# A change to a kernel

A Trainium2 kernel in raw Bass. Each change is traced through the code before it is run; then its result is given, and at the end why.

## The inputs

From the reference program:

~~~python
kernel_name = 'mk_flamingo_gated_d1_seqx_r8_4ade9b'
~~~

The reference program's inputs, by name, type and shape:

~~~text
x: float32 [64, 128, 128]
ctx_768: float32 [64, 77, 96]
mask_BxS2_bf1: bool [64, 77]
g_xattn: float32 [1]
g_ffn: float32 [1]
L0_xattn_Wq: float32 [128, 128]
L0_xattn_Wk: float32 [96, 128]
L0_xattn_Wv: float32 [96, 128]
L0_xattn_Wo: float32 [128, 128]
L0_ffn_Wg: float32 [128, 8]
L0_ffn_W11: float32 [8, 128, 256]
L0_ffn_W12: float32 [8, 128, 256]
L0_ffn_W2: float32 [8, 256, 128]
~~~

## The kernel

This version passes the check below. Parts that the changes do not touch are left out, as marked.

~~~python
from contextlib import ExitStack
import concourse.bass as bass
from concourse import mybir
P = 128
ALU = mybir.AluOpType
ACT = mybir.ActivationFunctionType
F32 = mybir.dt.float32
F32R = mybir.dt.float32r
BF16 = mybir.dt.bfloat16
U8 = mybir.dt.uint8
AX_X = mybir.AxisListType.X
HEADS = 16
TOPK = 2
U32 = mybir.dt.uint32
I32 = mybir.dt.int32
HD = 8
GROUPS = 4
HPG = HEADS // GROUPS
KA = 64
UNROLL = 4
LN_EPS = 1e-5
GATE_EPS = 1e-8
HIGH = 0xFFFFF000
MASKED = 3.3895313892515355e38
def flamingo_block(nc, x, ctx_in, mask, g_xattn, g_ffn, wq, wk, wv, wo, wg, w11, w12, w2, out):
    NB, T, D = x.shape
    C = ctx_in.shape[1]
    M = mask.shape[1]
    E, _, I = w11.shape
    KB = M - KA
    HPC = 8
    RB = HPC * KB
    NC_A = HEADS // 2
    NC_B = HEADS // HPC
    SW = HPG * M
    VW = HD + 1
    IC = I // P
    NTOK = NB * T
    TILES_PAD = E
    TILES = TOPK * NTOK // P + E
    SCALE = float(HD) ** -0.5
    assert T == P and D == P and HEADS * HD == D and RB <= P and SW <= 512
    with ExitStack() as es:
        def sb(name, shape, dt=F32):
            return es.enter_context(nc.sbuf_tensor(name, shape, dt))
        def sem(name):
            return es.enter_context(nc.semaphore(name))
        x_all = sb("x_all", [P, NB, D])
# ... lines 49 to 58 left out
        SLOTS = NTOK + P
        ROW = D + 4
        expert_in = nc.dram_tensor("expert_in", [E * SLOTS + TILES_PAD * P, ROW], F32, kind="Internal")
        expert_out = nc.dram_tensor("expert_out", [TOPK * NTOK, D], F32, kind="Internal")
        pay = sb("pay", [P, UNROLL, TOPK, ROW])
        PADDING = 1 << 20
# ... lines 65 to 72 left out
        PACK_BITS = (E * SLOTS).bit_length()
        PACK = 1 << PACK_BITS
        tile_f = sb("tile_f", [P, TILES])
        tile_i = sb("tile_i", [P, 4, TILES], I32)
        TAB_TAIL, TAB_TILES = 1, 13
# ... lines 78 to 88 left out
        YR = 4
        CB = 4
# ... lines 91 to 110 left out
        rden = sb("rden", [P, 2, HEADS])
        onorm = sb("onorm", [P, 2, HEADS, HD])
        bnst = sb("bnst", [P, 2, 2, 6])
# ... lines 114 to 119 left out
        lrt = sb("lrt", [P, 2, 3, E])
        m8 = sb("m8", [P, 2, E])
        ix8 = sb("ix8", [P, 2, E], U32)
# ... lines 123 to 130 left out
        s_x = [sem(f"s_x{i}") for i in range(6)]
# ... lines 132 to 150 left out
        pb_done = sem("pb_done")
# ... lines 152 to 157 left out
        pv_done = sem("pv_done")
        wo_done = sem("wo_done")
        rden_done = sem("rden_done")
        onorm_done = sem("onorm_done")
        wo_taken = sem("wo_taken")
        x1_done = sem("x1_done")
        m8_kept = sem("m8_kept")
        max8_done = sem("max8_done")
        ix8_done = sem("ix8_done")
        pick_done = sem("pick_done")
        row8_done = sem("row8_done")
        prow_done = sem("prow_done")
        next_done = sem("next_done")
        dest_done = sem("dest_done")
# ... lines 172 to 195 left out
        s_scaled = sem("s_scaled")
        bn1_done = sem("bn1_done")
        bn2_done = sem("bn2_done")
        mv_done = sem("mv_done")
        var_done = sem("var_done")
# ... lines 201 to 210 left out
        class Plan:
            def __init__(self, total, unroll, first, loop0, loop1, last):
                assert first % unroll == 0 and loop0 % unroll == 0 and loop1 % unroll == 0
                self.total, self.unroll, self.first, self.loop0, self.loop1, self.last = total, unroll, first, loop0, loop1, last
        class Step:
            def __init__(self, plan, j, off, looped):
                self.plan, self.j, self.off, self.looped = plan, j, off, looped
            def has(self, lag):
                return self.looped or 0 <= self.plan.unroll * self.j + self.off + lag < self.plan.total
            def at(self, n):
                return not self.looped and self.plan.unroll * self.j + self.off == n
            def n(self, k):
                return self.j * self.plan.unroll + (self.off + k)
            def par(self, lag):
                return (self.off + lag) % 2
            def slot(self, lag, ring=4):
                return (self.off + lag) % ring
            def turn(self, lag, ring=4):
                return self.j * (self.plan.unroll // ring) + (self.off + lag) // ring
        def run(eng, plan, step, before_loop=lambda: None, turn=lambda j, looped: None):
            u = plan.unroll
            for s in range(plan.first, plan.loop0):
# ... lines 233 to 247 left out
        LAGS = {
            sc_done: (0,), max_done: (0,), sub_done: (0,), exp_done: (-1,), vkq_done: (2,), vkq_copied: (2,),
            pa_done: (-1,), pb_done: (-1,), pc_done: (-1, -2), pa_copied: (-1,), pb_copied: (-1,), pc_copied: (-1, -2),
            xt_done: (3, -4), xt_copied: (3, -4), pv_done: (-1,), wo_done: (-2, -6), rden_done: (-2,), onorm_done: (-2,),
            x1_done: (-3,), wo_taken: (4, -7), bn1_done: (4,), bn2_done: (-3,), mv_done: (4, -3), var_done: (4, -3), shift_done: (4, -3),
            rstd_done: (4, -3), xn1_done: (3,), xn2_done: (-4,), pay_done: (-5,), max8_done: (-6,), ix8_done: (-6,),
            m8_kept: (-6,), pick_done: (-6,), row8_done: (-7,), prow_done: (-7,), next_done: (-7,), dest_done: (-8,),
            tok_done: (-8,), high_done: (2,), qh_done: (1,), low_done: (2,), kh_done: (2,), kl_done: (1,), vbd_done: (1,),
            xe_done: (2,), xe_copied: (2,), h_done: (0,), silu_done: (0,), f_done: (0,), w1_copied: (2,),
            y_done: (-2,), y_copied: (-2,), to_done: (-2,),
        }
        def need(eng, s, signal, step=0):
            first, last = max(LAGS[signal]), min(LAGS[signal])
            if s.looped:
                eng.wait_ge(signal, s.n(step + first + 1))
                return
            count = min(s.n(step) + first + 1, s.plan.total + first - last)
            if count > 0:
                eng.wait_ge(signal, count)
        def batch(t, s, lag):
            return t[:, bass.ds(s.n(lag), 1)] if s.looped else t[:, s.n(lag):s.n(lag) + 1]
        def rows(t, s, lag):
            return batch(t, s, lag).rearrange("p a d -> p (a d)")
        XC = [0, 2, 6, LOOP0 + 4, 29, 46, NB]
        XN = len(XC) - 1
        MASKS_FIRST = 8
        EARLY, VALUES, ROUTING = 5, 4, 8
        def spread_keys(eng, s, lag, part):
            k = s.par(lag)
            return eng.tensor_tensor(out=kbd[:, k, part, :, :], in0=(kq_high, kq_low)[part][:, k, 0:M].unsqueeze(1).to_broadcast([P, HEADS, M]),
                                     in1=khead[:, :].unsqueeze(2).to_broadcast([P, HEADS, M]), op=ALU.mult)
        with ExitStack() as ps_es:
            def pb(name, shape, dt=F32):
                return ps_es.enter_context(nc.psum_tensor(name, shape, dt))
            ps_s = pb("ps_s", [P, GROUPS, 512])
            ps_ao = pb("ps_ao", [P, 512])
            ps_bw = pb("ps_bw", [P, 512])
            ps_c = pb("ps_c", [P, 512])
# ... lines 286 to 288 left out
            def _(sp):
                def load_x(k):
                    sp.dma_start(x_all[:, XC[k]:XC[k + 1], :],
                                 x[XC[k]:XC[k + 1], :, :].rearrange("b t d -> t b d")).then_inc(s_x[k], 16)
                load_x(0)
                for dst, src in ((wv_s[0:C, :], wv), (wk_s[0:C, :], wk), (wq_s[:, :], wq)):
# ... lines 295 to 308 left out
                _, ends = nc.values_load_multi_w_load_instructions(
                    eint[0:1, 0, :], engines=[mybir.EngineType.SP], min_val=0, max_val=E * SLOTS - P,
                    skip_runtime_bounds_check_because="an expert has at most NTOK rows of its NTOK + P")
                for row in ends:
                    sp.dma_start(expert_in[bass.ds(row, P), :], padrow[:, :]).then_inc(s_tail, 16)
                sp.wait_ge(s_tail, (TILES_PAD + E) * 16)
            @block.gpsimd
            def _(pool):
# ... lines 317 to 322 left out
                pool.affine_select(out=band[:, :], in_=band[:, :], compare_op=ALU.is_ge, fill=0.0,
                                   base=0, pattern=[[-HD, HEADS]], channel_multiplier=1).then_inc(const_early, 1)
                pool.wait_ge(const_early, 4)
                pool.affine_select(out=band[:, :], in_=band[:, :], compare_op=ALU.is_ge, fill=0.0,
                                   base=HD - 1, pattern=[[HD, HEADS]], channel_multiplier=-1).then_inc(const_early, 1)
                pool.wait_ge(const_early, EARLY)
                def constants_of_values():
# ... lines 330 to 334 left out
                    pool.affine_select(out=v[:, :, 0], in_=v[:, :, 0], compare_op=ALU.is_ge, fill=0.0,
                                       base=KA - 1, pattern=[[0, HEADS // 2]], channel_multiplier=-1)
                    pool.affine_select(out=v[:, :, 1], in_=v[:, :, 1], compare_op=ALU.is_ge, fill=0.0,
                                       base=-KA, pattern=[[0, HEADS // 2]], channel_multiplier=1)
                    w = vhead[:, 1, :].rearrange("p (a b) -> p a b", b=HPC)
                    pool.affine_select(out=w, in_=w, compare_op=ALU.is_ge, fill=0.0,
# ... lines 341 to 345 left out
                    for r in range(UNROLL):
                        pool.tensor_copy(out=vbd[:, r, :, :, HD], in_=vhead[:, :, :])
                def constants_of_routing():
                    pool.memset(ustri[:, :], 1.0).then_inc(const_pool, 1)
# ... lines 350 to 372 left out
                def step(s):
                    if s.at(-3):
                        constants_of_values()
                        pool.wait_ge(const_dve, 2)
                    if s.at(1):
                        constants_of_routing()
                    if s.has(1):
# ... lines 380 to 382 left out
                    if s.has(1):
                        need(pool, s, vkq_copied, -1)
                        need(pool, s, pv_done, -2)
                        src = vkq[:, s.par(1), 0:2 * D].rearrange("p (c h d) -> p (c h) d", c=2, d=HD)
                        pool.tensor_tensor(out=vbd[:, s.slot(1), :, :, 0:HD].rearrange("p c h d -> p (c h) d"), in0=src,
                                           in1=vhead[:, :, :].rearrange("p c h -> p (c h)").unsqueeze(2).to_broadcast([P, 2 * HEADS, HD]),
                                           op=ALU.mult).then_inc(vbd_done, 1)
                    if s.has(4) or s.has(-3):
                        k = s.slot(0)
                        need(pool, s, var_done)
                        pool.tensor_tensor(out=rstd[:, k, :], in0=vare[:, k, :], in1=neg_half[:, :],
                                           op=ALU.pow).then_inc(rstd_done, 1)
                        need(pool, s, rstd_done)
                        pool.tensor_tensor(out=shift[:, k, :], in0=neg_mean[:, k, :], in1=rstd[:, k, :], op=ALU.mult).then_inc(shift_done, 1)
                    if s.has(-7):
                        k = s.par(-7)
                        need(pool, s, wo_taken)
                        need(pool, s, next_done, -1)
                        pool.tensor_tensor(out=row8[:, k, :], in0=lrt[:, s.par(0), 1, :], in1=nextrow[:, :], op=ALU.add).then_inc(row8_done, 1)
                        need(pool, s, row8_done)
                        pool.tensor_tensor(out=prow[:, k, :, :], in0=pick[:, k, :, :],
                                           in1=row8[:, k, :].unsqueeze(1).to_broadcast([P, TOPK, E]), op=ALU.mult).then_inc(prow_done, 1)
                        need(pool, s, prow_done)
                    if s.has(-8):
                        need(pool, s, pay_done, -3)
# ... lines 408 to 411 left out
                    if s.has(-7):
                        pool.tensor_tensor(out=nextrow[:, :], in0=nextrow[:, :], in1=lrt[:, s.par(0), 2, :], op=ALU.add).then_inc(next_done, 1)
                    if s.has(-8):
                        for c in range(TOPK):
# ... lines 416 to 422 left out
            def _(act):
                def load_ctx(s, lag):
                    k = s.slot(lag)
                    src = ctx_in[bass.ds(s.n(lag), 1), :, :].rearrange("a c m -> (a c) m") if s.looped else ctx_in[s.n(lag), :, :]
                    act.dma_start(ctxT[:, k, :], src).then_inc(s_ctx[k], 16)
                for b in range(FIRST + 6):
                    load_ctx(Step(attend, 0, b, False), 0)
                act.dma_start(mask_u8[:, :], mask.rearrange("b m -> (b m)").unsqueeze(0).to_broadcast([P, NB * M])).then_inc(s_mask, 16)
                act.dma_start(gains[:, 0:1], g_xattn.unsqueeze(0).to_broadcast([P, 1])).then_inc(s_g, 16)
                act.dma_start(gains[:, 1:2], g_ffn.unsqueeze(0).to_broadcast([P, 1])).then_inc(s_g, 16)
                def step(s):
                    if s.at(-1):
                        act.wait_ge(s_g, 32)
                        act.activation(gains[:, :], gains[:, :], ACT.Tanh).then_inc(const_act, 1)
                    if s.has(-4):
# ... lines 438 to 440 left out
                        k = s.slot(-1)
                        act.activation(xn2[:, s.par(-4), :], rows(x_all, s, -4), ACT.Identity, bias=shift[:, k, 1:2],
                                       scale=rstd[:, k, 1:2]).then_inc(xn2_done, 1)
                    if s.has(3):
                        need(act, s, shift_done, -1)
                        need(act, s, xt_done, -2)
                        k = s.slot(-1)
                        act.activation(xn1[:, s.par(3), :], rows(x_all, s, 3), ACT.Identity, bias=shift[:, k, 0:1],
                                       scale=rstd[:, k, 0:1]).then_inc(xn1_done, 1)
                    if s.has(-1):
# ... lines 451 to 457 left out
                    if s.has(-1):
                        need(act, s, pa_done)
                        act.activation(probT[:, 0:512], ps_ao[:, :], ACT.Copy).then_inc(pa_copied, 1)
                        need(act, s, pb_done)
                        act.activation(probT[:, 512:1024], ps_bw[:, :], ACT.Copy).then_inc(pb_copied, 1)
                    if s.has(-1) or s.has(-2):
                        need(act, s, pc_done)
                        act.activation(probT[:, 1024:1408], ps_c[:, 0:384], ACT.Copy).then_inc(pc_copied, 1)
                    if s.has(3) or s.has(-4):
                        need(act, s, xt_done)
                        act.activation(xt[:, s.par(0), :], ps_t[:, 0:2 * P], ACT.Copy).then_inc(xt_copied, 1)
# ... lines 469 to 472 left out
                    if s.has(-5):
                        if s.looped or s.has(-9):
                            act.wait_ge(scat[s.slot(-9)], (s.turn(-9) + 1) * (TOPK * 16))
                        need(act, s, xn2_done, -1)
                        if s.at(5):
                            act.wait_ge(const_pool, ROUTING)
                        act.activation(pay[:, s.slot(-5), :, 0:D], xn2[:, s.par(-5), :].unsqueeze(1).to_broadcast([P, TOPK, D]),
                                       ACT.Copy).then_inc(pay_done, 1)
                    if s.has(-6):
                        need(act, s, max8_done)
                        act.activation(rows(m8_all, s, -6), m8[:, s.par(-6), :], ACT.Copy).then_inc(m8_kept, 1)
                    if s.has(6):
                        need(act, s, vkq_done)
# ... lines 486 to 490 left out
            def _(pe):
                pe.wait_ge(const_early, 4)
                pe.wait_ge(const_dve, 1)
                def step(s):
                    if s.at(-2):
                        pe.wait_ge(s_w, 3 * 16)
                        pe.wait_ge(wk_scaled, 1)
                    if s.at(0):
                        pe.wait_ge(mask_done, 1)
                        pe.wait_ge(s_wo, 2 * 16)
                    if s.at(6):
                        pe.wait_ge(const_pool, ROUTING)
                    if s.at(MASKS_FIRST):
                        pe.wait_ge(mask_done, 2)
                    if s.has(0):
# ... lines 506 to 510 left out
                        need(pe, s, sub_done, -1)
                        bias = mask_b[0:1, bass.ds(s.n(0), 1), :] if s.looped else mask_b[0:1, s.n(0):s.n(1), :]
                        for q_part, k_part in ((0, 0), (0, 1), (1, 0)):
                            for g in range(GROUPS):
                                pe.matmul(ps_s[:, g, 0:SW], (q_high[:, k, :], kq_low[:, k, M:])[q_part],
                                          kbd[:, k, k_part, g * HPG:(g + 1) * HPG, :].rearrange("p h m -> p (h m)"),
                                          start=(q_part == 0 and k_part == 0), stop=False)
                        for g in range(GROUPS):
                            last = pe.matmul(ps_s[:, g, 0:SW], ones_b[0:1, :], bias.to_broadcast([1, HPG, M]), start=False, stop=True)
                        last.then_inc(sc_done, 1)
                    if s.has(2):
# ... lines 522 to 529 left out
                    if s.has(-1):
                        pr = prob[:, s.par(-1), :]
                        need(pe, s, exp_done)
                        need(pe, s, onorm_done)
                        for c in range(NC_A):
                            dst = (ps_ao, ps_bw)[c // 4]
                            if c == 4:
                                need(pe, s, wo_taken)
                            last = pe.transpose(dst[:, (c % 4) * P:(c % 4 + 1) * P], pr[:, c * P:(c + 1) * P], ident[:, :])
                            if c % 4 == 3:
                                last.then_inc((pa_done, pb_done)[c // 4], 1)
                    if s.has(-1) or s.has(-2):
                        need(pe, s, pc_copied, -1)
                        last = None
                        if s.has(-1):
                            for c in range(NC_B):
                                last = pe.transpose(ps_c[0:RB, c * P:(c + 1) * P], pr[:, HEADS * KA + c * RB:HEADS * KA + (c + 1) * RB], ident[:, :])
                        if s.has(-2):
                            need(pe, s, onorm_done)
                            last = pe.transpose(ps_c[:, 2 * P:3 * P],
                                                onorm[:, s.par(-2), :, :].rearrange("p h d -> p (h d)"), ident[:, :])
                        last.then_inc(pc_done, 1)
                    if s.has(3) or s.has(-4):
                        need(pe, s, vkq_copied)
                        need(pe, s, xt_copied, -1)
# ... lines 555 to 561 left out
                    if s.has(-1):
# ... lines 563 to 565 left out
                        for c in range(NC_A):
                            if c == 4:
                                need(pe, s, pb_copied)
                            pe.matmul(ps_ao[:, 2 * c * VW:2 * (c + 1) * VW], probT[:, c * P:(c + 1) * P],
                                      vb[:, 0, 2 * c:2 * c + 2, :].rearrange("p h d -> p (h d)"),
                                      start=(c == 0), stop=False)
                        need(pe, s, pc_copied)
                        for c in range(NC_B):
                            last = pe.matmul(ps_ao[:, c * HPC * VW:(c + 1) * HPC * VW],
                                             probT[0:RB, 1024 + c * P:1024 + (c + 1) * P],
                                             vb[0:RB, 1, c * HPC:(c + 1) * HPC, :].rearrange("p h d -> p (h d)"),
                                             start=False, stop=(c == NC_B - 1))
                        last.then_inc(pv_done, 1)
                    if s.has(-2) or s.has(-6):
                        need(pe, s, pc_copied)
                        need(pe, s, pb_copied)
                        need(pe, s, xt_copied, -1)
                        need(pe, s, wo_taken)
                        if s.has(-2):
                            last = pe.matmul(ps_bw[:, 0:D], probT[:, 1280:1408], wo_s[:, :], start=True, stop=True)
                        if s.has(-5):
                            last = pe.matmul(ps_bw[:, D:D + E], xt[:, 1 - s.par(0), P:2 * P], wg_s[:, :], start=True, stop=True)
                        if s.has(-6):
                            need(pe, s, pick_done)
                            for col, lhs in ((D + E, ustri), (D + 2 * E, ones_b)):
                                for k in range(TOPK):
                                    last = pe.matmul(ps_bw[:, col:col + E], lhs[:, :], pick[:, s.par(-6), k, :],
                                                     start=(k == 0), stop=(k == TOPK - 1))
                        last.then_inc(wo_done, 1)
                run(pe, attend, step)
            @block.vector
            def _(dve):
                dve.memset(ps_t[:, 0:2 * P], 0.0)
                dve.memset(ps_bw[:, D:D + 3 * E], 0.0)
                dve.memset(ps_c[:, 0:3 * P], 0.0)
                dve.memset(mv[:, :, :, :], 1.0).then_inc(const_dve, 1)
                dve.wait_ge(const_early, EARLY)
                dve.tensor_copy(out=khead[:, :], in_=band[:, :]).then_inc(const_dve, 1)
                dve.wait_ge(const_dve, 2)
                dve.wait_ge(s_x[0], 16)
                def make_mask(lo, hi):
                    dve.tensor_scalar(out=mask_b[:, lo:hi, :].rearrange("p b m -> p (b m)"), in0=mask_u8[:, lo * M:hi * M],
                                      scalar1=-1.0, scalar2=MASKED, op0=ALU.add, op1=ALU.mult).then_inc(mask_done, 1)
                def step(s):
                    if s.at(-3):
                        dve.wait_ge(s_w, 3 * 16)
                        dve.tensor_scalar(out=wk_s[0:C, :], in0=wk_s[0:C, :], scalar1=SCALE, scalar2=None,
                                          op0=ALU.mult).then_inc(wk_scaled, 1)
                    if s.at(-2):
                        dve.wait_ge(s_mask, 16)
                        make_mask(0, MASKS_FIRST)
                    if s.at(4):
                        make_mask(MASKS_FIRST, NB)
                    if s.at(3):
                        dve.wait_ge(const_act, 1)
                    if s.at(6):
                        dve.wait_ge(const_pool, ROUTING)
                    if s.has(-2):
                        need(dve, s, pv_done, -1)
                        o = ps_ao[:, 0:HEADS * VW].rearrange("p (h d) -> p h d", d=VW)
                        dve.reciprocal(out=rden[:, s.par(0), :], in_=o[:, :, HD]).then_inc(rden_done, 1)
                        need(dve, s, rden_done)
                        dve.tensor_tensor(out=onorm[:, s.par(-2), :, :], in0=o[:, :, 0:HD],
                                          in1=rden[:, s.par(0), :].unsqueeze(2).to_broadcast([P, HEADS, HD]),
                                          op=ALU.mult).then_inc(onorm_done, 1)
                    if s.has(4):
                        if not s.looped and s.n(4) in XC[1:3]:
                            dve.wait_ge(s_x[XC.index(s.n(4))], 16)
                        dve.bn_stats(out=bnst[:, s.par(0), 0, :], in_=rows(x_all, s, 4)).then_inc(bn1_done, 1)
                    if s.has(-3):
                        need(dve, s, wo_done, -1)
                        dve.scalar_tensor_tensor(out=rows(x_all, s, -3), in0=ps_bw[:, 0:D], scalar=gains[:, 0:1],
                                                 in1=rows(x_all, s, -3), op0=ALU.mult, op1=ALU.add).then_inc(x1_done, 1)
                    need(dve, s, wo_done, -1)
                    need(dve, s, next_done, -2)
                    need(dve, s, x1_done)
                    dve.tensor_copy(out=lrt[:, s.par(0), :, :].rearrange("p a e -> p (a e)"), in_=ps_bw[:, D:D + 3 * E]).then_inc(wo_taken, 1)
                    if s.has(-3):
                        dve.bn_stats(out=bnst[:, s.par(0), 1, :], in_=rows(x_all, s, -3)).then_inc(bn2_done, 1)
                    if s.has(4):
                        need(dve, s, bn1_done)
                    if s.has(-3):
                        need(dve, s, bn2_done)
                    need(dve, s, wo_taken)
                    need(dve, s, m8_kept, -2)
                    if s.has(-8):
                        need(dve, s, prow_done, -1)
                        if s.looped or s.has(-10):
                            dve.wait_ge(scat[s.slot(-10)], (s.turn(-10) + 1) * (TOPK * 16))
                        with nc.allow_low_precision(reason="one term is not zero, a whole number below 2 ** 24"):
                            dve.tensor_reduce(out=dest[:, s.par(-8), :], in_=prow[:, s.par(-8), :, :], axis=AX_X,
                                              op=ALU.add).then_inc(dest_done, 1)
                    if s.has(-6):
                        dve.max(out=m8[:, s.par(-6), :], in_=lrt[:, s.par(0), 0, :]).then_inc(max8_done, 1)
                    if s.has(4):
                        last = dve.bn_aggr(out=mv[:, s.slot(0), 0, :], in_=bnst[:, s.par(0), 0, :])
                    if s.has(-3):
                        last = dve.bn_aggr(out=mv[:, s.slot(0), 1, :], in_=bnst[:, s.par(0), 1, :])
                    if s.has(4) or s.has(-3):
                        last.then_inc(mv_done, 1)
                        need(dve, s, mv_done)
                        k = s.slot(0)
                        dve.tensor_scalar(out=neg_mean[:, k, :], in0=mv[:, k, :, 0], scalar1=-1.0, scalar2=None, op0=ALU.mult)
                        if s.has(-6):
                            need(dve, s, max8_done)
                            need(dve, s, pick_done, -2)
                        dve.tensor_scalar(out=vare[:, k, :], in0=mv[:, k, :, 1], scalar1=LN_EPS, scalar2=None,
                                          op0=ALU.add).then_inc(var_done, 1)
                    if s.has(-6):
                        if not s.has(4) and not s.has(-3):
                            need(dve, s, max8_done)
                            need(dve, s, pick_done, -2)
                        dve.max_index(out=ix8[:, s.par(-6), :], in_max=m8[:, s.par(-6), :], in_values=lrt[:, s.par(0), 0, :]).then_inc(ix8_done, 1)
                    if s.has(-6):
                        need(dve, s, ix8_done)
                        need(dve, s, prow_done, -1)
                        dve.tensor_tensor(out=pick[:, s.par(-6), :, :], in0=iota_e[:, :, :],
                                          in1=ix8[:, s.par(-6), 0:TOPK].unsqueeze(2).to_broadcast([P, TOPK, E]),
                                          op=ALU.is_equal).then_inc(pick_done, 1)
                    if s.has(0):
                        sc = ps_s[:, :, 0:SW].rearrange("p g (h m) -> p g h m", m=M)
                        need(dve, s, sc_done)
                        dve.tensor_reduce(out=smax[:, s.par(0), :].rearrange("p (g h) -> p g h", g=GROUPS), in_=sc, axis=AX_X,
                                          op=ALU.max).then_inc(max_done, 1)
                        need(dve, s, max_done)
                        need(dve, s, pc_done, -1)
                        for lo, hi in ((0, KA), (KA, M)):
                            part = prob[:, s.par(0), HEADS * lo:HEADS * hi].rearrange("p (g h m) -> p g h m", g=GROUPS, h=HPG)
                            top = smax[:, s.par(0), :].rearrange("p (g h) -> p g h", g=GROUPS).unsqueeze(3)
                            last = dve.tensor_tensor(out=part, in0=sc[:, :, :, lo:hi],
                                                     in1=top.to_broadcast([P, GROUPS, HPG, hi - lo]), op=ALU.subtract)
                        last.then_inc(sub_done, 1)
                    if s.has(2):
                        need(dve, s, sc_done)
                        need(dve, s, kl_done, -1)
                        need(dve, s, qh_done, -1)
                        need(dve, s, vkq_copied)
                        k = s.par(2)
                        both = vkq[:, k, 2 * D:2 * D + M + P]
                        dve.tensor_scalar(out=kq_high[:, k, :].bitcast(U32), in0=both.bitcast(U32), scalar1=HIGH, scalar2=None,
                                          op0=ALU.bitwise_and).then_inc(high_done, 1)
                        need(dve, s, high_done)
                        dve.tensor_tensor(out=kq_low[:, k, :], in0=both, in1=kq_high[:, k, :], op=ALU.subtract).then_inc(low_done, 1)
                        spread_keys(dve, s, 2, 0).then_inc(kh_done, 1)
                def all_x():
                    for k in range(3, XN):
                        dve.wait_ge(s_x[k], 16)
                run(dve, attend, step, all_x)
                links = [0]
                def link(ins):
                    links[0] += 1
                    ins.then_inc(s_tab, 1)
                    dve.wait_ge(s_tab, links[0])
                dve.wait_ge(m8_kept, NB)
                dve.tensor_tensor(out=gate_d[:, :, :], in0=m8_all[:, :, :],
                                  in1=m8_all[:, :, 0:1].to_broadcast([P, NB, E]), op=ALU.subtract).then_inc(s_gate_d, 1)
                dve.wait_ge(next_done, NB)
                link(dve.tensor_copy(out=eint[:, 0, :], in_=nextrow[:, :]))
                link(dve.tensor_tensor(out=etab[:, 0, :], in0=nextrow[:, :], in1=eoff[:, :], op=ALU.subtract))
                link(dve.tensor_scalar(out=eint[:, 1, :], in0=etab[:, 0, :], scalar1=float(P - 1), scalar2=None, op0=ALU.add))
                link(dve.tensor_scalar(out=eint[:, 2, :], in0=eint[:, 1, :], scalar1=7, scalar2=None, op0=ALU.arith_shift_right))
                link(dve.tensor_copy(out=etab[:, 1, :], in_=eint[:, 2, :]))
                n_j = etab[:, 1, :].unsqueeze(1).to_broadcast([P, E, E])
                link(dve.tensor_tensor(out=past[:, 0:E, :], in0=n_j, in1=lower[:, :, :], op=ALU.mult))
                dve.tensor_reduce(out=etab[:, 2, :], in_=past[:, 0:E, :], axis=AX_X, op=ALU.add)
                link(dve.tensor_scalar(out=etab[:, 3, :], in0=etab[:, 1, :], scalar1=-float(P), scalar2=float(PACK + SLOTS),
                                       op0=ALU.mult, op1=ALU.add))
                link(dve.tensor_tensor(out=past[:, :, :], in0=iota_t[:, :].unsqueeze(2).to_broadcast([P, TILES, E]),
                                       in1=etab[:, 2, :].unsqueeze(1).to_broadcast([P, TILES, E]), op=ALU.is_ge))
                link(dve.tensor_tensor(out=pastr[:, :, :], in0=past[:, :, :],
                                       in1=etab[:, 3, :].unsqueeze(1).to_broadcast([P, TILES, E]), op=ALU.mult))
                with nc.allow_low_precision(reason="whole numbers below 2 ** 24"):
                    link(dve.tensor_reduce(out=tile_i[:, 2, :], in_=pastr[:, :, :], axis=AX_X, op=ALU.add))
                link(dve.tensor_scalar(out=tile_i[:, 3, :], in0=tile_i[:, 2, :], scalar1=PACK_BITS, scalar2=None, op0=ALU.arith_shift_right))
                dve.tensor_scalar(out=tile_i[:, 0, :], in0=tile_i[:, 3, :], scalar1=float(E - 1), scalar2=None, op0=ALU.min)
                link(dve.scalar_tensor_tensor(out=tile_f[:, :], in0=tile_i[:, 3, :], scalar=-float(PACK), in1=tile_i[:, 2, :],
                                              op0=ALU.mult, op1=ALU.add))
                link(dve.scalar_tensor_tensor(out=tile_i[:, 1, :], in0=iota_t[:, :], scalar=float(P), in1=tile_f[:, :],
                                              op0=ALU.mult, op1=ALU.add))
                assert links[0] == TAB_TILES
        with ExitStack() as ps_es:
            def pb2(name, shape, dt=F32):
                return ps_es.enter_context(nc.psum_tensor(name, shape, dt))
# ... lines 749 to 751 left out
            block = ps_es.enter_context(nc.Block())
            def load_table(engine, values, which, lag, j, looped):
                n0 = j * experts.unroll
                first, last = lag, experts.unroll + lag
                if not looped:
                    first, last = max(first, -n0), min(last, TILES - n0)
                values.clear()
                if last > first:
                    cols = tile_i[0:1, which, bass.ds(n0 + first, last - first)] if looped else tile_i[0:1, which, n0 + first:n0 + last]
                    _, loaded = nc.values_load_multi_w_load_instructions(
                        cols, engines=[engine], min_val=0, max_val=(E - 1, E * SLOTS + (TILES_PAD - 1) * P)[which],
                        skip_runtime_bounds_check_because="the vector engine has clamped the experts, and the rows follow from "
                                                          "counts that add up to the tiles")
                    values.update(zip(range(first, last), loaded))
            @block.sync
            def _(sp):
                row_of = {}
                def step(s):
                    if s.has(3):
                        row = row_of[s.off + 3]
                        need(sp, s, to_done, -3)
                        sp.dma_start(xe[:, s.slot(3, 8), :], expert_in[bass.ds(row, P), :]).then_inc(xe_in[s.slot(3, 8)], 16)
                run(sp, experts, step, turn=lambda j, looped: load_table(mybir.EngineType.SP, row_of, 1, 3, j, looped))
            @block.gpsimd
            def _(pool):
                def step(s):
                    if s.has(-2) or s.has(-3):
                        need(pool, s, to_done, -1)
                    if s.has(-2):
                        need(pool, s, y_copied)
                        pool.tensor_tensor(out=to[:, s.slot(-2), :], in0=xe[:, s.slot(-2, 8), D:D + 1].bitcast(U32), in1=no_row[:, :],
                                           op=ALU.add).then_inc(to_done, 1)
                    if s.has(-3):
                        pool.indirect_dma_start(out=expert_out[:, :], out_offset=bass.IndirectOffsetOnAxis(ap=to[:, s.slot(-3), :], axis=0),
                                                in_=ye[:, s.slot(-3), :], in_offset=None, bounds_check=TOPK * NTOK - 1,
                                                oob_is_err=False).then_inc(y_out[s.slot(-3)], 16)
# ... lines 788 to 791 left out
            def _(act):
                def step(s):
                    if s.has(2):
                        need(act, s, xe_done)
                        act.activation(xeT[:, s.slot(2), :], ps_x[:, s.par(0), 0:P], ACT.Copy).then_inc(xe_copied, 1)
                    if s.has(0):
                        need(act, s, h_done)
                        need(act, s, f_done, -2)
                        act.activation(sg[:, s.par(0), :], ps_h[:, s.slot(0), 0:I], ACT.Silu).then_inc(silu_done, 1)
                run(act, experts, step)
            @block.tensor
            def _(pe):
                pe.wait_ge(s_wffn, (2 + E) * 16)
                expert_of = {}
                def step(s):
# ... lines 807 to 818 left out
                    if s.off == 0:
                        load_table(mybir.EngineType.PE, expert_of, 0, -2, s.j, s.looped)
                    if s.has(-2):
                        e = expert_of[s.off - 2]
# ... lines 823 to 830 left out
            def _(dve):
                gate_links = [0]
                def link(ins):
                    gate_links[0] += 1
                    ins.then_inc(s_gate, 1)
                    dve.wait_ge(s_gate, gate_links[0])
                def gates():
                    dve.wait_ge(s_gate_exp, 1)
                    link(dve.tensor_reduce(out=gate_s[:, 0, :], in_=gate_d[:, :, :], axis=AX_X, op=ALU.add))
                    link(dve.tensor_tensor(out=gate_s[:, 1, :], in0=gate_d[:, :, 0], in1=gate_d[:, :, 1], op=ALU.add))
                    link(dve.scalar_tensor_tensor(out=gate_s[:, 2, :], in0=gate_s[:, 0, :], scalar=GATE_EPS, in1=gate_s[:, 1, :],
                                                  op0=ALU.mult, op1=ALU.add))
                    link(dve.reciprocal(out=gate_s[:, 0, :], in_=gate_s[:, 2, :]))
                    for k in range(TOPK):
                        link(dve.scalar_tensor_tensor(out=gate_w[:, k, :], in0=gate_d[:, :, k], scalar=gains[:, 1:2], in1=gate_s[:, 0, :],
                                                      op0=ALU.mult, op1=ALU.mult))
                expert_of = {}
                def step(s):
                    if s.has(0):
                        need(dve, s, silu_done)
                        need(dve, s, y_done, -2)
                        dve.tensor_tensor(out=ff[:, s.slot(0), :], in0=sg[:, s.par(0), :], in1=ps_h[:, s.slot(0), I:2 * I],
                                          op=ALU.mult).then_inc(f_done, 1)
                    if s.has(-2):
                        if s.looped or s.has(-6):
                            dve.wait_ge(y_out[s.slot(-2)], (s.turn(-6) + 1) * 16)
                        need(dve, s, y_done)
                        dve.tensor_copy(out=ye[:, s.slot(-2), :], in_=ps_y[:, s.par(0), 0:D]).then_inc(y_copied, 1)
                    if s.off == 0:
                        load_table(mybir.EngineType.DVE, expert_of, 0, 2, s.j, s.looped)
                    if s.has(2):
                        e = expert_of[s.off + 2]
                        need(dve, s, h_done, -2)
                        dve.tensor_scalar(out=w1e[:, s.slot(2), :], in0=w1_s[:, bass.ds(e, 1), :].rearrange("p a n -> p (a n)"),
                                          scalar1=1.0, scalar2=None, op0=ALU.mult).then_inc(w1_copied, 1)
                gates()
                dve.wait_ge(s_wffn, (2 + E) * 16)
                run(dve, experts, step)
        NCH = NB // CB
        with nc.Block() as block:
            def chunk(t, j):
                return t[:, bass.ds(j * CB, CB), :]
            @block.sync
            def _(sp):
                def load(j, c):
                    for k in range(TOPK):
                        src = expert_out[bass.ds(j * (CB * T) + k * NTOK, CB * T), :].rearrange("(b t) d -> t b d", t=T)
                        sp.dma_start(yk[:, c, k, :, :], src).then_inc(s_y[c], 16)
                def store(j):
                    sp.dma_start(out[bass.ds(j * CB, CB), :, :].rearrange("b t d -> t b d"), chunk(x_all, j)).then_inc(s_out, 16)
                for c in range(YR):
                    load(c, c)
# ... lines 883 to 892 left out
            def _(act):
                with act.Fori(0, NCH // YR) as j:
                    for c in range(YR):
                        act.wait_ge(s_y[c], (j + 1) * (TOPK * 16))
                        for b in range(CB):
                            i = j * (YR * CB) + (c * CB + b)
                            last = act.activation(yk[:, c, 1, b, :], yk[:, c, 1, b, :], ACT.Copy, scale=gate_w[:, 1, bass.ds(i, 1)])
                        last.then_inc(s_scaled, 1)
            @block.vector
            def _(dve):
                with dve.Fori(0, NCH // YR) as j:
                    for c in range(YR):
                        dve.wait_ge(s_y[c], (j + 1) * (TOPK * 16))
                        x1 = chunk(x_all, j * YR + c)
                        for b in range(CB):
                            i = j * (YR * CB) + (c * CB + b)
                            last = dve.scalar_tensor_tensor(out=yk[:, c, 0, b, :], in0=yk[:, c, 0, b, :], scalar=gate_w[:, 0, bass.ds(i, 1)],
                                                            in1=x1[:, b, :], op0=ALU.mult, op1=ALU.add)
                        last.then_inc(s_half_sum, 1)
                        dve.wait_ge(s_half_sum, j * YR + (c + 1))
                        dve.wait_ge(s_scaled, j * YR + (c + 1))
                        dve.tensor_tensor(out=x1, in0=yk[:, c, 0, :, :], in1=yk[:, c, 1, :, :], op=ALU.add).then_inc(s_sum, 1)
_INS = ['x', 'ctx_768', 'mask_BxS2_bf1', 'g_xattn', 'g_ffn', 'L0_xattn_Wq', 'L0_xattn_Wk', 'L0_xattn_Wv', 'L0_xattn_Wo',
        'L0_ffn_Wg', 'L0_ffn_W11', 'L0_ffn_W12', 'L0_ffn_W2']
def kernel(**inputs):
# ... lines 918 to 922 left out
    for name in _INS:
# ... lines 924 to 932 left out
        args.append(nc.dram_tensor(f"in_{name}", a.shape, mybir.dt.from_np(a.dtype), kind="ExternalInput").ap())
    shape = arrays["in_x"].shape
    args.append(nc.dram_tensor("out", shape, F32, kind="ExternalOutput").ap())
# ... lines 936 to 939 left out
~~~

## The check

Each version is built for the chip and then run in the instruction-level simulator with its race detector on. The run must end, and the outputs must be finite and agree with the reference within bounds. A version can fail by a data race, a semaphore race, a deadlock, NaN or inf, wrong values, a read of memory that it has not written, or a refusal by the build. The simulator fills memory that was never written with NaN and refuses most reads of bytes that still belong to an earlier tile.

## Change 1, to the kernel above

~~~diff
--- before.py
+++ after.py
@@ -620,34 +620,15 @@
                         dve.wait_ge(const_act, 1)
                     if s.at(6):
                         dve.wait_ge(const_pool, ROUTING)
-                    if s.has(-2):
-                        need(dve, s, pv_done, -1)
-                        o = ps_ao[:, 0:HEADS * VW].rearrange("p (h d) -> p h d", d=VW)
-                        dve.reciprocal(out=rden[:, s.par(0), :], in_=o[:, :, HD]).then_inc(rden_done, 1)
-                        need(dve, s, rden_done)
-                        dve.tensor_tensor(out=onorm[:, s.par(-2), :, :], in0=o[:, :, 0:HD],
-                                          in1=rden[:, s.par(0), :].unsqueeze(2).to_broadcast([P, HEADS, HD]),
-                                          op=ALU.mult).then_inc(onorm_done, 1)
-                    if s.has(4):
-                        if not s.looped and s.n(4) in XC[1:3]:
-                            dve.wait_ge(s_x[XC.index(s.n(4))], 16)
-                        dve.bn_stats(out=bnst[:, s.par(0), 0, :], in_=rows(x_all, s, 4)).then_inc(bn1_done, 1)
                     if s.has(-3):
                         need(dve, s, wo_done, -1)
                         dve.scalar_tensor_tensor(out=rows(x_all, s, -3), in0=ps_bw[:, 0:D], scalar=gains[:, 0:1],
                                                  in1=rows(x_all, s, -3), op0=ALU.mult, op1=ALU.add).then_inc(x1_done, 1)
                     need(dve, s, wo_done, -1)
                     need(dve, s, next_done, -2)
-                    need(dve, s, x1_done)
                     dve.tensor_copy(out=lrt[:, s.par(0), :, :].rearrange("p a e -> p (a e)"), in_=ps_bw[:, D:D + 3 * E]).then_inc(wo_taken, 1)
-                    if s.has(-3):
-                        dve.bn_stats(out=bnst[:, s.par(0), 1, :], in_=rows(x_all, s, -3)).then_inc(bn2_done, 1)
-                    if s.has(4):
-                        need(dve, s, bn1_done)
-                    if s.has(-3):
-                        need(dve, s, bn2_done)
+                    need(dve, s, m8_kept, -2)
                     need(dve, s, wo_taken)
-                    need(dve, s, m8_kept, -2)
                     if s.has(-8):
                         need(dve, s, prow_done, -1)
                         if s.looped or s.has(-10):
@@ -655,30 +636,50 @@
                         with nc.allow_low_precision(reason="one term is not zero, a whole number below 2 ** 24"):
                             dve.tensor_reduce(out=dest[:, s.par(-8), :], in_=prow[:, s.par(-8), :, :], axis=AX_X,
                                               op=ALU.add).then_inc(dest_done, 1)
+                    if s.has(-3):
+                        dve.bn_stats(out=bnst[:, s.par(0), 1, :], in_=rows(x_all, s, -3)).then_inc(bn2_done, 1)
                     if s.has(-6):
                         dve.max(out=m8[:, s.par(-6), :], in_=lrt[:, s.par(0), 0, :]).then_inc(max8_done, 1)
+                    if s.has(4):
+                        if not s.looped and s.n(4) in XC[1:3]:
+                            dve.wait_ge(s_x[XC.index(s.n(4))], 16)
+                        dve.bn_stats(out=bnst[:, s.par(0), 0, :], in_=rows(x_all, s, 4)).then_inc(bn1_done, 1)
+                    if s.has(-2):
+                        need(dve, s, pv_done, -1)
+                        o = ps_ao[:, 0:HEADS * VW].rearrange("p (h d) -> p h d", d=VW)
+                        dve.reciprocal(out=rden[:, s.par(0), :], in_=o[:, :, HD]).then_inc(rden_done, 1)
+                    if s.has(-6):
+                        need(dve, s, pick_done, -2)
+                    if not s.has(-2):
+                        if s.has(4):
+                            need(dve, s, bn1_done)
+                        if s.has(-3):
+                            need(dve, s, bn2_done)
+                        if s.has(-6):
+                            need(dve, s, max8_done)
+                    if s.has(-2):
+                        need(dve, s, rden_done)
+                        dve.tensor_tensor(out=onorm[:, s.par(-2), :, :], in0=o[:, :, 0:HD],
+                                          in1=rden[:, s.par(0), :].unsqueeze(2).to_broadcast([P, HEADS, HD]),
+                                          op=ALU.mult).then_inc(onorm_done, 1)
                     if s.has(4):
                         last = dve.bn_aggr(out=mv[:, s.slot(0), 0, :], in_=bnst[:, s.par(0), 0, :])
                     if s.has(-3):
                         last = dve.bn_aggr(out=mv[:, s.slot(0), 1, :], in_=bnst[:, s.par(0), 1, :])
                     if s.has(4) or s.has(-3):
                         last.then_inc(mv_done, 1)
+                    if s.has(-6):
+                        dve.max_index(out=ix8[:, s.par(-6), :], in_max=m8[:, s.par(-6), :], in_values=lrt[:, s.par(0), 0, :]).then_inc(ix8_done, 1)
+                    if s.has(4) or s.has(-3):
                         need(dve, s, mv_done)
                         k = s.slot(0)
                         dve.tensor_scalar(out=neg_mean[:, k, :], in0=mv[:, k, :, 0], scalar1=-1.0, scalar2=None, op0=ALU.mult)
-                        if s.has(-6):
-                            need(dve, s, max8_done)
-                            need(dve, s, pick_done, -2)
                         dve.tensor_scalar(out=vare[:, k, :], in0=mv[:, k, :, 1], scalar1=LN_EPS, scalar2=None,
                                           op0=ALU.add).then_inc(var_done, 1)
                     if s.has(-6):
-                        if not s.has(4) and not s.has(-3):
-                            need(dve, s, max8_done)
-                            need(dve, s, pick_done, -2)
-                        dve.max_index(out=ix8[:, s.par(-6), :], in_max=m8[:, s.par(-6), :], in_values=lrt[:, s.par(0), 0, :]).then_inc(ix8_done, 1)
-                    if s.has(-6):
+                        if not s.has(-8):
+                            need(dve, s, prow_done, -1)
                         need(dve, s, ix8_done)
-                        need(dve, s, prow_done, -1)
                         dve.tensor_tensor(out=pick[:, s.par(-6), :, :], in0=iota_e[:, :, :],
                                           in1=ix8[:, s.par(-6), 0:TOPK].unsqueeze(2).to_broadcast([P, TOPK, E]),
                                           op=ALU.is_equal).then_inc(pick_done, 1)
~~~

### Trace

1. Diff, hunk by hunk, all in the vector engine's attention `step(s)`.
 - The reciprocal/onorm block (`ps_ao`, `rden`, `onorm`; `pv_done`, `rden_done`, `onorm_done`) leaves the top of the step.
 - `bn_stats` for lag 4 (`x_all`, `bnst[...,0,:]`, `s_x`, `bn1_done`) moves below `dve.max`.
 - `need(dve, s, x1_done)` before the `lrt` copy is deleted. `bn_stats` for lag -3 moves below the `dest` reduction.
 - The waits on `bn1_done` and `bn2_done` that did not depend on `s.has(-2)` go; they, with `max8_done`, remain only under `if not s.has(-2)`.
 - `m8_kept` and `wo_taken` waits swap.
 - `max_index` moves between the `bn_aggr` pair and the `mv_done` wait. `pick_done, -2` is waited earlier. `prow_done, -1` before `pick` becomes conditional on `not s.has(-8)`.
 No shapes, operands or allocations change.

2. Deleted `x1_done` wait, first consumer: `bn_stats(... in_=rows(x_all, s, -3))` reads the row that `scalar_tensor_tensor` has just written. The Trainium skill's VectorE page warns that DRAIN does not make a same-engine read after write safe and that a semaphore is needed. Is there still one? Queue order is now x1, `lrt` copy with `.then_inc(wo_taken, 1)`, `need(dve, s, wo_taken)`, `dest` reduction, `bn_stats`.
 At n=10: x1 takes row 7, and the copy raises `wo_taken` to 15 (LAGS first is 4, so the count is 10+4+1). The wait asks for 15. The copy sits behind x1 on an engine with a strict FIFO queue and one pipeline, so its completion comes after x1's. The same use is seen at the start: three memsets without an increment are covered by the `mv` memset's `const_dve`, on which the PE relies before writing those banks. The read is ordered by the `wo_taken` wait.

3. Second consumer of that wait: the PE overwrites `ps_bw` after `need(pe, s, wo_taken)`, at c==4. Could x1 still be reading `ps_bw[:, 0:D]`? `wo_taken` for this step is raised by the later copy out of the same bank, which finishes after x1. The bank is released only after both reads. x1 and the copy themselves read different columns and write `x_all` and `lrt`, so neither depends on the other.

4. The `lrt` copy's own hazards. It writes `lrt[:, s.par(0)]`, last used two steps earlier. The pool's last reader there is the `nextrow` add, `next_done`; `need(dve, s, next_done, -2)` at n=10 asks for 10-2-7+1=2, and indices 0 and 1 are the pool steps 7 and 8. Step 8 is the reader in question. The vector engine's own readers, `max` and `max_index`, were closed by `ix8_done` in step 8. The line stands unchanged.

5. Removed `bn1_done`/`bn2_done` waits when `s.has(-2)`. `bn_aggr` reads `bnst` parts 0 and 1. Queue order: `bn_stats` -3, `max`, `bn_stats` 4, `reciprocal` with `rden_done`, then `need(dve, s, rden_done)`, onorm, `bn_aggr`. At n=10 `rden_done` must reach 9, which is exactly this step's reciprocal (index 8). All three predecessors complete before it, so `bnst` and `m8` are both settled.

6. First trips, where `has(-2)` is false. At n=0: `has(4)` true, `has(-3)` and `has(-6)` false; the `not s.has(-2)` branch waits on `bn1_done`, count 5, raised by this step's `bn_stats`. At n=2 and n=3 `has(-2)` is true and `rden_done` covers `bn1`. With `total` = NB, at the tail n=NB+2: `has(-2)` false (index NB), `has(-3)` true (NB-1), `has(-6)` true: `bn2_done` and `max8_done` are both waited. At n=NB+3: only `max8_done`, and `bn_aggr` is skipped. Every combination with a reader has its wait.

7. `max_index` needs `m8` and `lrt`, and overwrites `ix8[:, s.par(-6)]`, read by `pick` two steps back. `need(dve, s, pick_done, -2)` stands under `if s.has(-6)` above it, and `max8` is covered by step 5 or 6. Its increment `ix8_done` is still waited before `pick`. `mv_done` is raised by the last `bn_aggr` and waited before `neg_mean`; the interposed `max_index` touches neither buffer.

8. `prow_done` before `pick`: `pick[par(-6)]` held index n-8, which the pool read in its step n-1. With `has(-8)`, the `dest` block waits `prow_done, -1` earlier in the same step: n=10 gives 10-1-7+1=3, so index 2 = n-8 is done. Without `has(-8)`, n is 6 or 7 and the count is -1 or 0, so there is nothing to protect. At the tail `has(-6)` with n≥8 implies `has(-8)`. The PE's read of `pick` from step n-2 is behind `wo_done, -1`.

9. onorm moved late: is anything harmed that took `wo_taken` to mean onorm finished? PE: `need(pe, s, onorm_done)` precedes the transposes into `ps_ao` and again the transpose of `onorm`, and ACT's read of `ps_ao` follows `pa_done`. So `ps_ao` cannot be rewritten, nor its bank touched by another engine, while reciprocal and onorm read. `rden[par(0)]` and `onorm[par(-2)]` from two steps earlier: the former is read only on this engine, by the onorm product, whose `onorm_done` the PE waits for before its `pv_done` of step s-1; the latter was read by the PE before that `pv_done`, waited here by `pv_done, -1`. ACT lines 451-457 and PE lines 506-510, 522-529, 555-561 are left out; nothing printed depends on the lost implication.

10. Deadlock question: PE step s now waits for onorm behind `wo_done, -1`, `next_done, -2`, `m8_kept, -2`, `prow_done, -1` and `scat` for index n-10. These come from PE step s-1, pool s-2, ACT s-2, pool s-1, and a DMA issued at pool step s-2. Pool step s-1 in turn asks for `wo_taken` and `var_done` of step s-1, already issued. `pv_done, -1` precedes `wo_done, -1` in the same PE step. No edge reaches PE step s. The `s_x` wait comes from DMAs that load x; the first rows' waits are before bn_stats still.

11. WAR on `neg_mean`, `vare`, `mv` (4 slots): pool's reads of step s-4. DVE step s-1 ended with `vkq_copied`, which needs `xn1` and hence `shift_done` of about step s-3. The waits involved have not moved. `m8[par(-6)]`: `m8_kept, -2` stays before `max`.

12. Weighing: no fault found. The riskiest new access is `bn_stats` of the x1 row without its own `x1_done` wait, closed by `need(dve, s, wo_taken)` after a later instruction on the same in-order engine; next is `bn_aggr` behind `rden_done`. The forecast is a pass, with residual doubt from the left-out lines.

Verdict before the run: it passes the check (chance of passing: 90 in 100).

### Result

The version failed with a data race.

~~~text
PsumBankConflict: PSUM bank conflict (core 0): DVE READ(ps_bw) and the earlier PE WRITE(ps_bw) both use PSUM bank 5, partitions 0-31, and nothing orders them: the earlier instruction is PE instruction #60 and engine DVE is only synchronized with PE instructions through #52.
Prior Instruction I-1883 :  PE Matmult out=[dt.float32@ps_bw_set+384:[[512, 128], [1, 128]]] in=[dt.float32@ident_set:[[128, 128], [1, 128]], dt.float32@prob_set+896:[[2464, 128], [1, 128]]] start_tensor_calc=True stop_tensor_calc=True is_transpose=True tile_size=(128, 128) tile_position=(0, 0)  update:S[pb_done]++1
Current Instruction I-3765 : DVE TensorCopy out=[dt.float32@lrt_set:[[48, 128], [1, 24]]] in=[dt.float32@ps_bw_set+128:[[512, 128], [1, 24]]]  update:S[wo_taken]++1
~~~

## Trying a fix

The earlier access is the PE's transpose c == 7 (`ps_bw` +384, `prob` +896, buffer 0), raising `pb_done`; the current one is the vector engine's copy into `lrt` buffer 0. They fit PE step 1 and vector step 2. There `need(dve, s, wo_done, -1)` computes 2-1-2+1 = 0, so it emits no wait. Before the change `need(dve, s, pv_done, -1)`, count 1, stood above the copy and covered PE step 1. The change moved it below. From n=3 `wo_done` asks for at least 1 and covers step n-1. A repair must order the copy behind the transposes and ACT's `pb_copied` read of the same bank. `pv_done` follows both, since the PE waits for `pb_copied` before it; `pb_done` would leave ACT's read open.

~~~diff
--- before.py
+++ after.py
@@ -627,4 +627,5 @@
                     need(dve, s, wo_done, -1)
                     need(dve, s, next_done, -2)
+                    need(dve, s, pv_done, -1)
                     dve.tensor_copy(out=lrt[:, s.par(0), :, :].rearrange("p a e -> p (a e)"), in_=ps_bw[:, D:D + 3 * E]).then_inc(wo_taken, 1)
                     need(dve, s, m8_kept, -2)
@@ -646,5 +647,4 @@
                         dve.bn_stats(out=bnst[:, s.par(0), 0, :], in_=rows(x_all, s, 4)).then_inc(bn1_done, 1)
                     if s.has(-2):
-                        need(dve, s, pv_done, -1)
                         o = ps_ao[:, 0:HEADS * VW].rearrange("p (h d) -> p h d", d=VW)
                         dve.reciprocal(out=rden[:, s.par(0), :], in_=o[:, :, HD]).then_inc(rden_done, 1)
~~~

At n=2 the copy now waits for `pv_done` 1, behind PE step 1's transposes and ACT's copy. Later `pv_done` precedes the `wo_done` already waited for, so no new cycle arises; at the tail the count is capped at NB. The reciprocal stays behind the same wait in queue order, and onorm remains late. The remaining risk is a second fault hidden by the first, likely in a left-out line that relied on `wo_taken` implying onorm. Chance of passing: 86 in 100.

The patched version passed the check.

The pass confirms that ordering the copy behind `pv_done` clears the conflict; the patched version was not run on a chip. It cures the fault by moving one wait back above the copy, and the reciprocal and onorm stay late. At n=2 the copy waits for the value matmuls too, where `pb_copied` would have ordered both accesses to the bank. Any overlap of the copy with those matmuls is given up.

## Why change 1 failed

The deciding rule, in the message and on the Trainium skill's PSUM page, is that two engines may not touch one bank and quadrant at once, even in different columns. Before the change the wait at the top of the step protected the copy. A chip would be harmed if the accesses overlap: `PSUM_COLLISION`, status 1004, even though step 2's `lrt` has no consumer (`s.has(-6)` is false).

The trace in hindsight. The false conclusion is step 12's "no fault found". The gap is in step 9. It asked what the late onorm harms and named `pv_done, -1`, but only for `ps_ao`, `rden` and `onorm`, not for what that wait had ordered on `ps_bw`. Step 3 looked at `ps_bw` in one direction only, the PE overwriting after the vector engine's reads.

Step 10 noted that "`pv_done, -1` precedes `wo_done, -1` in the same PE step", which makes `wo_done` look like a full substitute. The two counts were not compared at n=2, although the copy carries no `s.has` guard and so runs in that step. Step 6 visited n=2 but only for `bn_aggr`.

Step 11's argument for `neg_mean`, `vare` and `mv` is also incomplete: `vkq_copied` is waited only under `if s.has(2)`, which the tail steps lack. It also counts `mv` among the pool's reads, but the printed pool code reads `neg_mean` and `vare` and never `mv`. The pass of the patched version shows no fault there, but does not supply the missing argument.

To carry over. When a semaphore wait moves below an access, recount the remaining waits at the first steps, where a pipeline lag can make one of them empty, and check every buffer and PSUM bank that the moved wait ordered, in both directions.
